# Extra spare TensorE products around the routed sums and the lookup in the second layer's attention loop

A Trainium2 kernel in raw Bass, reviewed for correctness before it was run.

## The reference

~~~python
import numpy as np
import jax
import jax.numpy as jnp
def _softmax(x, axis=-1):
    return jax.nn.softmax(x, axis=axis)
def _gelu(x):
    return jax.nn.gelu(x, approximate=True)
def _silu(x):
    return jax.nn.silu(x)
def _sigmoid(x):
    return jax.nn.sigmoid(x)
def _layernorm(x, axis=-1, eps=1e-05):
    m = jnp.mean(x, axis=axis, keepdims=True)
    v = jnp.var(x, axis=axis, keepdims=True)
    return (x - m) / jnp.sqrt(v + eps)
def _scatter_add(tgt, idx, src, axis=0):
    return tgt.at[idx].add(src)
def _segment_sum(src, seg, n):
    return jax.ops.segment_sum(src, seg, n)
kernel_name = 'mk_seq_preln_d2_jaxref_r8_dfd815'
def setup_inputs(seed: int=0):
    np.random.seed(seed)
    _w = jnp.asarray
    def _L0_attn_setup():
        import jax, jax.numpy as jnp
        import numpy as np
        import math
        HID_DIM = 128
        NUM_HEADS = 8
        QK_DIM = HID_DIM // 8
        key = jax.random.key(seed)
        ks = jax.random.split(key, 7)
        B, M, C = (4, 256, HID_DIM)
        gain = math.sqrt(2.0)
        def xavier(k, fan_in, fan_out):
            std = gain * math.sqrt(2.0 / (fan_in + fan_out))
            a = math.sqrt(3.0) * std
            return jax.random.uniform(k, (fan_out, fan_in), jnp.float32, -a, a)
        x = jax.random.normal(ks[0], (B, M, C), jnp.float32)
        Wq = xavier(ks[1], C, QK_DIM)
        Wk = xavier(ks[2], C, QK_DIM)
        Wv = xavier(ks[3], C, C)
        bq = jnp.zeros((QK_DIM,), jnp.float32)
        bk = jnp.zeros((QK_DIM,), jnp.float32)
        bv = jnp.zeros((C,), jnp.float32)
        gamma = jnp.zeros((1,), jnp.float32)
        return {'x': x, 'Wq': Wq, 'bq': bq, 'Wk': Wk, 'bk': bk, 'Wv': Wv, 'bv': bv, 'gamma': gamma}
    _L0_attn_in = _L0_attn_setup()
    def _L0_ffn_setup():
        import jax, jax.numpy as jnp
        import numpy as np
        E, D, H, K, SH = (64, 128, 96, 6, 192)
        ROUTED_SCALE = 2.5
        key = jax.random.key(seed)
        ks = jax.random.split(key, 9)
        s = 0.02
        return {'hidden_states': jax.random.normal(ks[0], (1, 512, D), jnp.float32), 'gate_w': jax.random.normal(ks[1], (D, E), jnp.float32) * s, 'gate_bias': jax.random.normal(ks[2], (E,), jnp.float32) * s, 'all_gate_proj': jax.random.normal(ks[3], (E, D, H), jnp.float32) * s, 'all_up_proj': jax.random.normal(ks[4], (E, D, H), jnp.float32) * s, 'all_down_proj': jax.random.normal(ks[5], (E, H, D), jnp.float32) * s, 'sh_gate': jax.random.normal(ks[6], (D, SH), jnp.float32) * s, 'sh_up': jax.random.normal(ks[7], (D, SH), jnp.float32) * s, 'sh_down': jax.random.normal(ks[8], (SH, D), jnp.float32) * s}
    _L0_ffn_in = _L0_ffn_setup()
    def _L1_attn_setup():
        import jax, jax.numpy as jnp
        import numpy as np
        EMBED_DIM = 128
        NUM_HEADS = 8
        NUM_POINTS = 4
        B, N = (4, 1024)
        key = jax.random.key(seed)
        ks = jax.random.split(key, 8)
        C, H, P = (EMBED_DIM, NUM_HEADS, NUM_POINTS)
        sc = 1.0 / np.sqrt(C)
        x = jax.random.normal(ks[0], (B, N, C), dtype=jnp.float32)
        W_off = jax.random.normal(ks[1], (C, H * P * 2), dtype=jnp.float32) * sc
        b_off = jax.random.normal(ks[2], (H * P * 2,), dtype=jnp.float32) * 0.1
        W_attn = jax.random.normal(ks[3], (C, H * P), dtype=jnp.float32) * sc
        b_attn = jax.random.normal(ks[4], (H * P,), dtype=jnp.float32) * 0.1
        W_out = jax.random.normal(ks[5], (C, C), dtype=jnp.float32) * sc
        b_out = jax.random.normal(ks[6], (C,), dtype=jnp.float32) * 0.1
        return {'x': x, 'W_off': W_off, 'b_off': b_off, 'W_attn': W_attn, 'b_attn': b_attn, 'W_out': W_out, 'b_out': b_out}
    _L1_attn_in = _L1_attn_setup()
    def _L1_ffn_setup():
        import jax, jax.numpy as jnp
        import numpy as np
        TOP_K = 2
        key = jax.random.key(seed)
        k1, k2, k3, k4 = jax.random.split(key, 4)
        B, S, H, I, E = (2, 256, 128, 512, 8)
        return {'hidden_states': jax.random.normal(k1, (B, S, H), jnp.float32), 'gate_w': jax.random.normal(k2, (E, H), jnp.float32) * 0.02, 'gate_up_proj': jax.random.normal(k3, (E, 2 * I, H), jnp.float32) * 0.02, 'down_proj': jax.random.normal(k4, (E, H, I), jnp.float32) * 0.02}
    _L1_ffn_in = _L1_ffn_setup()
    _d = {'L0_attn_x': _L0_attn_in['x'], 'L0_attn_Wq': _L0_attn_in['Wq'], 'L0_attn_bq': _L0_attn_in['bq'], 'L0_attn_Wk': _L0_attn_in['Wk'], 'L0_attn_bk': _L0_attn_in['bk'], 'L0_attn_Wv': _L0_attn_in['Wv'], 'L0_attn_bv': _L0_attn_in['bv'], 'L0_attn_gamma': _L0_attn_in['gamma'], 'L0_ffn_gate_w': _L0_ffn_in['gate_w'], 'L0_ffn_gate_bias': _L0_ffn_in['gate_bias'], 'L0_ffn_all_gate_proj': _L0_ffn_in['all_gate_proj'], 'L0_ffn_all_up_proj': _L0_ffn_in['all_up_proj'], 'L0_ffn_all_down_proj': _L0_ffn_in['all_down_proj'], 'L0_ffn_sh_gate': _L0_ffn_in['sh_gate'], 'L0_ffn_sh_up': _L0_ffn_in['sh_up'], 'L0_ffn_sh_down': _L0_ffn_in['sh_down'], 'L1_attn_W_off': _L1_attn_in['W_off'], 'L1_attn_b_off': _L1_attn_in['b_off'], 'L1_attn_W_attn': _L1_attn_in['W_attn'], 'L1_attn_b_attn': _L1_attn_in['b_attn'], 'L1_attn_W_out': _L1_attn_in['W_out'], 'L1_attn_b_out': _L1_attn_in['b_out'], 'L1_ffn_gate_w': _L1_ffn_in['gate_w'], 'L1_ffn_gate_up_proj': _L1_ffn_in['gate_up_proj'], 'L1_ffn_down_proj': _L1_ffn_in['down_proj']}
    _x0 = _d['L0_attn_x']
    _d['L0_attn_x'] = jax.random.normal(jax.random.fold_in(jax.random.key(seed), 1), (1, 2048, 128), dtype=_x0.dtype)
    del _x0
    return _d
def reference(L0_attn_x, L0_attn_Wq, L0_attn_bq, L0_attn_Wk, L0_attn_bk, L0_attn_Wv, L0_attn_bv, L0_attn_gamma, L0_ffn_gate_w, L0_ffn_gate_bias, L0_ffn_all_gate_proj, L0_ffn_all_up_proj, L0_ffn_all_down_proj, L0_ffn_sh_gate, L0_ffn_sh_up, L0_ffn_sh_down, L1_attn_W_off, L1_attn_b_off, L1_attn_W_attn, L1_attn_b_attn, L1_attn_W_out, L1_attn_b_out, L1_ffn_gate_w, L1_ffn_gate_up_proj, L1_ffn_down_proj):
    def _L0_attn_ref(x, Wq, bq, Wk, bk, Wv, bv, gamma):
        import jax, jax.numpy as jnp
        import numpy as np
        import math
        HID_DIM = 128
        NUM_HEADS = 8
        QK_DIM = HID_DIM // 8
        B, M, C = x.shape
        H = NUM_HEADS
        dqk = QK_DIM // H
        dv = C // H
        q = (x @ Wq.T + bq).reshape(B, M, H, dqk)
        k = (x @ Wk.T + bk).reshape(B, M, H, dqk)
        v = (x @ Wv.T + bv).reshape(B, M, H, dv)
        scores = jnp.einsum('bmhd,bnhd->bhmn', q, k) / math.sqrt(dqk)
        scores = jnp.where(scores >= 0, scores, 0.2 * scores)
        beta = jax.nn.softmax(scores, axis=-1)
        out = jnp.einsum('bhmn,bnhd->bmhd', beta, v).reshape(B, M, C)
        return gamma * out + x
    def _L0_ffn_ref(hidden_states, gate_w, gate_bias, all_gate_proj, all_up_proj, all_down_proj, sh_gate, sh_up, sh_down):
        import jax, jax.numpy as jnp
        import numpy as np
        E, D, H, K, SH = (64, 128, 96, 6, 192)
        ROUTED_SCALE = 2.5
        orig_shape = hidden_states.shape
        x = hidden_states.reshape(-1, orig_shape[-1])
        T = x.shape[0]
        scores = jax.nn.sigmoid(x @ gate_w)
        _, topk_idx = jax.lax.top_k(scores + gate_bias[None, :], K)
        topk_w = jnp.take_along_axis(scores, topk_idx, axis=1)
        topk_w = topk_w / (topk_w.sum(-1, keepdims=True) + 1e-20) * ROUTED_SCALE
        mask = jnp.zeros((T, E), x.dtype).at[jnp.arange(T)[:, None], topk_idx].set(topk_w)
        def body(acc, expert):
            g, u, d, m = expert
            h = jax.nn.silu(x @ g) * (x @ u)
            return (acc + h @ d * m[:, None], None)
        routed, _ = jax.lax.scan(body, jnp.zeros_like(x), (all_gate_proj, all_up_proj, all_down_proj, mask.T))
        shared = jax.nn.silu(x @ sh_gate) * (x @ sh_up) @ sh_down
        return (routed + shared).reshape(orig_shape)
    def _L1_attn_ref(x, W_off, b_off, W_attn, b_attn, W_out, b_out):
        import jax, jax.numpy as jnp
        import numpy as np
        EMBED_DIM = 128
        NUM_HEADS = 8
        NUM_POINTS = 4
        B, N = (4, 1024)
        Bx, Nx, C = x.shape
        H, P = (NUM_HEADS, NUM_POINTS)
        off = (x @ W_off + b_off).reshape(Bx, Nx, H, P, 2)
        w = jax.nn.softmax((x @ W_attn + b_attn).reshape(Bx, Nx, H, P), axis=-1)
        idx = off[..., 0].astype(jnp.int32)
        idx = jnp.where(idx < 0, idx + C, idx)
        idx = jnp.clip(idx, 0, C - 1)
        x0 = x[:, 0, :]
        g = jnp.take_along_axis(x0, idx.reshape(Bx, -1), axis=1).reshape(Bx, Nx, H, P)
        s = jnp.sum(g * w, axis=(2, 3))
        out = jnp.broadcast_to(s[..., None], (Bx, Nx, C))
        return out @ W_out + b_out
    def _L1_ffn_ref(hidden_states, gate_w, gate_up_proj, down_proj):
        import jax, jax.numpy as jnp
        import numpy as np
        TOP_K = 2
        B, S, H = hidden_states.shape
        E = gate_w.shape[0]
        x = hidden_states.reshape(-1, H)
        T = x.shape[0]
        probs = jax.nn.softmax(x @ gate_w.T, axis=-1)
        w, idx = jax.lax.top_k(probs, TOP_K)
        w = w / jnp.sum(w, axis=-1, keepdims=True)
        combine = jnp.zeros((T, E), x.dtype).at[jnp.arange(T)[:, None], idx].add(w)
        def step(acc, inputs):
            gup, dn, ce = inputs
            g, u = jnp.split(x @ gup.T, 2, axis=-1)
            acc = acc + ce[:, None] * (jax.nn.silu(g) * u @ dn.T)
            return (acc, None)
        out, _ = jax.lax.scan(step, jnp.zeros_like(x), (gate_up_proj, down_proj, combine.T))
        return out.reshape(B, S, H)
    x = L0_attn_x
    x = x + _L0_attn_ref(_layernorm(x, axis=-1), L0_attn_Wq, L0_attn_bq, L0_attn_Wk, L0_attn_bk, L0_attn_Wv, L0_attn_bv, L0_attn_gamma)
    x = x + _L0_ffn_ref(_layernorm(x, axis=-1), L0_ffn_gate_w, L0_ffn_gate_bias, L0_ffn_all_gate_proj, L0_ffn_all_up_proj, L0_ffn_all_down_proj, L0_ffn_sh_gate, L0_ffn_sh_up, L0_ffn_sh_down)
    x = x + _L1_attn_ref(_layernorm(x, axis=-1), L1_attn_W_off, L1_attn_b_off, L1_attn_W_attn, L1_attn_b_attn, L1_attn_W_out, L1_attn_b_out)
    x = x + _L1_ffn_ref(_layernorm(x, axis=-1), L1_ffn_gate_w, L1_ffn_gate_up_proj, L1_ffn_down_proj)
    return x
_drawn_inputs = setup_inputs
def setup_inputs(seed=0):
    import zlib
    import numpy as np
    out = dict(_drawn_inputs(seed))
    spreads = {'L0_attn_bq': (0.0, 0.1), 'L0_attn_bk': (0.0, 0.1), 'L0_attn_bv': (0.0, 0.1)}
    factors = {'L0_ffn_gate_w': 8.0,
     'L0_ffn_gate_bias': 8.0,
     'L0_ffn_all_gate_proj': 8.0,
     'L0_ffn_all_up_proj': 8.0,
     'L0_ffn_all_down_proj': 8.0,
     'L0_ffn_sh_gate': 6.797,
     'L0_ffn_sh_up': 6.567,
     'L0_ffn_sh_down': 7.644,
     'L1_attn_b_attn': 6.478,
     'L1_attn_b_out': 7.775,
     'L1_ffn_gate_w': 8.0,
     'L1_ffn_gate_up_proj': 8.0,
     'L1_ffn_down_proj': 8.0}
    for name, (base, spread) in spreads.items():
        noise = np.random.default_rng([zlib.crc32(name.encode()), seed]).standard_normal(out[name].shape)
        drawn = base * np.exp(spread * noise) if base else spread * noise
        out[name] = jnp.asarray(drawn.astype(out[name].dtype))
    for name, factor in factors.items():
        out[name] = (out[name] * factor).astype(out[name].dtype)
    return out
~~~

## The kernel before

This version passed the check below.

Parts that the change does not touch are left out, as marked.

~~~python
import math
from contextlib import ExitStack
import concourse.bass as bass
import numpy as np
from concourse import mybir
P = 128
T = 2048
NT = T // P
BANK = 512
CH = 512
NC = T // CH
H = 8
DQK, DV = 2, 16
G = 2
HG = H // G
KROWS = 9 * DQK
KSC = KROWS + 3
EPS = 1e-5
E0, TOP0, SCALE0 = 64, 6, 2.5
E1, TOP1 = 8, 2
HP, PT = 32, 4
H0, SH = 96, 192
# ... lines 23 to 25 left out
NXP = 6
NYP = 4
I1 = 512
ROUND = 1.5 * 2.0 ** 23
XW = P + 1 + E1
LK = 2 * HP + E1 + 2
TILES1 = (T * TOP1 + E1 * (P - 1)) // P
BLOCKS1 = E1 * T // P
NXG = 7
NDG = 6
EARLY, LATE = (5, 4, 3), (2, 1, 0)
PAIRS_COPIED = 48
F32_COLS = [("ident", P), ("ksel", 2), ("psel", 2), ("bval", 1), ("aval", 1), ("selx", P), ("amask", 8),
            ("bdmask", 64), ("ones", P), ("selw", 2 * P), ("k16", NT), ("tri", E1 * E1), ("tileno", TILES1), ("tok", NT + 1), ("base0", E0), ("jno", 2)]
BF_COLS = [("identb", P), ("selb", 4 * P), ("sela", 2 * P), ("before", P), ("onesb", P)]
PF_COLS = [("vx", P), ("vy", P), ("rows", 2 * P)]
PB_COLS = [("ud", 2 * P), ("selq", 2 * P), ("selk", 4 * P)]
# ... lines 43 to 48 left out
FC, NF = columns(F32_COLS)
BC, NB = columns(BF_COLS)
PFC, NPF = columns(PF_COLS)
PBC, NPB = columns(PB_COLS)
DIRS = 32
PARTS = 3 * 2 * H * DQK
HIGH_PARTS, MIDDLE_PARTS = (1, 2, 4, 6), (3, 5, 7, 8)
def constants():
# ... lines 57 to 100 left out
    c["k16"] = np.tile(P * np.arange(NT), (P, 1))
    c["tri"] = np.tile(np.tril(np.ones((E1, E1))).reshape(1, -1), (P, 1))
    c["tileno"] = np.tile(np.arange(TILES1), (P, 1))
    c["tok"] = P * np.arange(NT + 1)[None, :] + p[:, None]
    c["base0"] = np.tile(T * np.arange(E0) + 1, (P, 1))
# ... lines 106 to 112 left out
def build(nc, a, out):
    f32, bf16, f32r, i32 = mybir.dt.float32, mybir.dt.bfloat16, mybir.dt.float32r, mybir.dt.int32
    ALU, ACT, AX = mybir.AluOpType, mybir.ActivationFunctionType, mybir.AxisListType
    ds = bass.ds
    zeros_dram = nc.dram_tensor("zeros_scratch", (4, P, P), f32, kind="Internal").ap()
    slots0_dram = nc.dram_tensor("slots0_scratch", (BLOCKS0 + 1, P, P), f32, kind="Internal").ap()
    y0_dram = nc.dram_tensor("y0_scratch", (2 * PAIRS0, P, P), f32, kind="Internal").ap()
    slots_dram = nc.dram_tensor("slots_scratch", (BLOCKS1 + 1, P, XW), f32, kind="Internal").ap()
    sums_dram = [nc.dram_tensor(f"sums_scratch{i}", (T + P, P), f32, kind="Internal").ap() for i in range(2)]
    ctx = ExitStack()
    with ctx:
        def sb(name, shape, dt=f32, stack=ctx):
            return stack.enter_context(nc.sbuf_tensor(name, shape, dt))
        sems = {}
        def sem(name):
            if name not in sems:
                sems[name] = ctx.enter_context(nc.semaphore(name))
            return sems[name]
        CF = sb("CF", [P, NF])
        CB = sb("CB", [P, NB], bf16)
        X = sb("X", [P, NT, P])
        XN = sb("XN", [P, NT, XW])
        XT = sb("XT", [P, T])
        TQ = sb("TQ", [P, CH])
# ... lines 137 to 164 left out
        PS = ctx.enter_context(nc.psum_tensor("PS", [P, 8 * BANK], f32))
# ... lines 166 to 180 left out
        PF = sb("PF", [P, NPF], f32, pre)
        CP = sb("CP", [P, NPB], bf16, pre)
        F = sb("F", [PARTS, T], f32, pre)
        TB = [sb(f"TB{i}", [PARTS, T], bf16, pre) for i in range(2)]
        SPL = sb("SPL", [PARTS + 1, T], bf16, pre)
# ... lines 186 to 190 left out
        VV = sb("VV", [P, G * P], bf16, pre)
        shift = sb("shift", [P, NT], f32, pre)
        MR = sb("MR", [P, G, NT, P], bf16, pre)
# ... lines 194 to 202 left out
        PB = [sb(f"PB{i}", [P, HG, CH], f32, att) for i in range(3)]
        QS = [sb(f"QS{g}", [P, T], bf16, att) for g in range(G)]
        QM = [sb(f"QM{g}", [P, T], bf16, att) for g in range(G)]
        KP = [[sb(f"KP{g}{hp}", [P, T], bf16, att) for hp in range(2)] for g in range(G)]
        VS = sb("VS", [P, NT, H, 32], f32, att)
        OT = [sb(f"OT{g}", [P, CH], f32, att) for g in range(G)]
# ... lines 209 to 211 left out
        XP = [sb(f"XP{i}", [P, 2, P], f32, experts) for i in range(NXP)]
        XQ = [sb(f"XQ{i}", [P, 2 * P], f32, experts) for i in range(2)] + [TQ[:, 0:2 * P]]
        WQ = [sb(f"WQ{i}", [P, 2 * H0], f32, experts) for i in range(6)]
        SP2 = [sb(f"SP{i}", [H0, CH], f32, experts) for i in range(2)]
        HP2 = [sb(f"HP{i}", [H0, CH], f32, experts) for i in range(2)]
        WDQ = [b[:, (2 + k) * P:(3 + k) * P] for b in SP2 + HP2 for k in range(2)]
        YP = [sb(f"YP{i}", [P, 2, P], f32, experts) for i in range(NYP)]
# ... lines 219 to 224 left out
        TSS, TSH = ([sb(f"{name}{i}", [H0, CH], f32, experts) for i in range(2)] for name in ("TSS", "TSH"))
# ... lines 226 to 238 left out
        GB = sb("GB", [P, NT, TOP0, P], f32, high)
# ... lines 240 to 242 left out
        OL = sb("OL", [P, 4, 2 * HP], f32, lk)
        TS = sb("TS", [P, 2, 4, 3 * HP], f32, lk)
        ix = [sb(f"ix{i}", [P, 4, HP], f32, lk) for i in range(4)]
        lmax = sb("lmax", [P, 4, 8], f32, lk)
        TI = sb("TI", [2 * HP, 2 * CH], bf16, lk)
        TW = sb("TW", [3 * HP, 2 * CH], f32, lk)
        OH = [sb(f"OH{i}", [P, CH], f32, lk) for i in range(4)]
        WE = [sb(f"WE{i}", [P, CH], f32, lk) for i in range(2)]
        AW = [sb(f"AW{i}", [P, CH], f32, lk) for i in range(2)]
        PR = [sb(f"PR{i}", [P, CH], f32, lk) for i in range(2)]
        wT = [PR[0][:, k * P:(k + 1) * P] for k in range(3)]
        SHS, SHH = ([OH[2 * k + i][0:H0, :] for i in range(2)] for k in range(2))
        dx = sb("dx", [P, 8], f32, lk)
        BD = sb("BD", [P, P // 2], f32, lk)
        DG = sb("DG", [P, NDG, TOP0, P], f32, lk)
# ... lines 258 to 262 left out
        MB = sb("MB", [P, NT, E1], bf16, lk)
# ... lines 264 to 289 left out
        XG = [sb(f"XG{i}", [P, XW], f32, sparse) for i in range(NXG)]
        XTT = [sb(f"XTT{i}", [P, P], f32, sparse) for i in range(2)]
        WB = [sb(f"WB{i}", [P, 2 * I1], f32, sparse) for i in range(2)]
        SG = [sb(f"SG{i}", [P, I1], f32, sparse) for i in range(2)]
        HT = [sb(f"HT{i}", [P, I1], f32, sparse) for i in range(2)]
        YO = [sb(f"YO{i}", [P, P], f32, sparse) for i in range(4)]
        hits = sb("hits", [P, 2, E1], f32, sparse)
        wslot = sb("wslot", [P, 4], f32, sparse)
        BS = sb("BS", [P, NT, P], f32, sparse)
# ... lines 299 to 301 left out
        HXY_READY, CORNERS_READY, MR_READY, Q_FINAL, TABLE_COLS, DX_READY, TABLES_READY = 1, 2, 3, 4, 5, 6, 7
        TERMS_AT = (1, 2, 4, 5)
        SHIFT_AT = {1: 3, 3: 6}
        IN_FLIGHT = 3
        GATHERS = [(t, k) for k in EARLY for t in range(NT if k > 3 else NT // 2)]
        EARLY_GATHERS = len(GATHERS)
        GATHERS += [(t, k) for t in range(NT) for k in (LATE if t < NT // 2 else (3,) + LATE)]
        PLACE = {pair: n for n, pair in enumerate(GATHERS)}
        PER_ROUND = 2 * NT
        HALF = CH // 2
        ROUNDS = [(c, g, None) for c in range(NC - 1) for g in range(G)] + [(NC - 1, g, half) for half in range(2) for g in range(G)]
        HALVES = 2 * (NC - 1)
        UNITS = [(rnd, n, hp) for rnd, (c, g, half) in enumerate(ROUNDS) for n in range(NT) for hp in (range(2) if half is None else (0,))]
        ROUND_START = [min(u for u, unit in enumerate(UNITS) if unit[0] == rnd) for rnd in range(len(ROUNDS))] + [len(UNITS)]
        N_PAIRS = len(UNITS)
        SUBS = [(0, 4), (4, 4), (8, 4), (12, 2), (14, 2)]
        NS = len(SUBS)
        PARTS_OF = [(0, 1), (2, 3), (4, 5), (6,), (7,)]
# ... lines 320 to 327 left out
        ACT_RELUS = (14, 25, 27, 31)
        LATE_RELUS = (18, 21, 25)
# ... lines 330 to 464 left out
        def _(pe):
# ... lines 466 to 701 left out
            shared(1, (3, 5), (4, 6))
            shared_down(0, TSH, 7)
            pe.wait_ge(sem("table_ready"), 1)
            shared_down(1, TSH, 2)
            def pair_turned(i):
                pe.wait_ge(sem(f"xp_loaded{i % NXP}"), 32 * (i // NXP + 1))
                if i >= 2:
                    pe.wait_ge(sem("xq_ready"), i - 1)
                if i == 3:
                    nc.tensor.transpose(PS[0:len(EARLY), BANK + 2 * P:BANK + 3 * P], furthest[:, :], ident)
                if i == 5:
                    mm(PS[0:1, BANK + 2 * P:BANK + 2 * P + len(EARLY)], furthest_of[:, :], cf("ident")[0:len(EARLY), 0:len(EARLY)],
                       start=True, stop=True)
                for k in range(2):
                    last = nc.tensor.transpose(PS[:, (i % 2) * BANK + k * P:(i % 2) * BANK + (k + 1) * P], XP[i % NXP][:, k, :], ident)
                last.then_inc(sem("pair_turned"), 1)
            def pair_gates(i):
                pe.wait_ge(sem("xq_ready"), i + 1)
                if i < PAIRS_COPIED:
                    pe.wait_ge(sem("wq_ready"), 4 * i + 3)
                else:
                    pe.wait_ge(sem("wq_even"), i - PAIRS_COPIED + 1)
                    pe.wait_ge(sem("wq_odd"), i - PAIRS_COPIED + 1)
                if i >= 2:
                    pe.wait_ge(sem("pair_hidden"), i - 1)
                for k in range(2):
                    x = slice(k * P, (k + 1) * P)
                    w = WQ[(2 * i + k) % 6]
                    mm(PS[0:H0, (2 + i % 2) * BANK + k * P:(2 + i % 2) * BANK + (k + 1) * P], w[:, 0:H0], XQ[i % 3][:, x],
                       start=True, stop=True)
                    last = mm(PS[0:H0, (4 + i % 2) * BANK + k * P:(4 + i % 2) * BANK + (k + 1) * P], w[:, H0:2 * H0], XQ[i % 3][:, x],
                              start=True, stop=True)
                last.then_inc(sem("pair_gates"), 1)
            experts = ()
            def pair_down(i):
                nonlocal experts
                pe.wait_ge(sem("pair_hidden"), i + 1)
                if i < PAIRS_COPIED:
                    pe.wait_ge(sem("wq_ready"), 4 * i + 4)
                if i >= 2:
                    pe.wait_ge(sem("yp_ready"), i - 1)
                for k in range(2):
                    down = WDQ[(2 * i + k) % 8] if i < PAIRS_COPIED else W0D[:, ds(experts[k][i % 4], 1), :].squeeze(1)
                    last = mm(PS[:, (6 + i % 2) * BANK + k * P:(6 + i % 2) * BANK + (k + 1) * P], HP2[i % 2][:, k * P:(k + 1) * P],
                              down, start=True, stop=True)
                last.then_inc(sem("pair_down"), 1)
                if i + 1 >= PAIRS_COPIED and (i + 1) % 4 == 0 and i + 1 < PAIRS0:
                    experts = [numbers(mybir.EngineType.PE, 0, k, i + 1, 4, E0 - 1) for k in range(2)]
            pe.wait_ge(sem("w0_loaded"), 32)
            pe.wait_ge(sem("table_ready"), 1)
            pair_turned(0)
            pair_turned(1)
            pair_turned(2)
            pe.wait_ge(sem("shared_added"), 2)
            pair_gates(0)
            for i in range(PAIRS0):
                if i + 1 < PAIRS0:
                    pair_gates(i + 1)
                if i + 3 < PAIRS0:
                    pair_turned(i + 3)
                pair_down(i)
            def routed(p):
                pe.wait_ge(sem("weights_spread"), 2 * p + 2)
                if p >= 2:
                    pe.wait_ge(sem("routed_added"), p // 2)
                for t, k in ((t, k) for t in (2 * p, 2 * p + 1) for k in EARLY + LATE):
                    g = PLACE[t, k]
                    pe.wait_ge(sem(f"gathered{g % IN_FLIGHT}"), 16 * (g // IN_FLIGHT + 1))
                    last = mm(routed_sums(t % 4), DG[:, t % NDG, k, :], GB[:, t, k, :], start=(k == EARLY[0]), stop=(k == LATE[-1]),
                              skip_group_check=True)
                last.then_inc(sem("routed_psum"), 1)
            def weight_sums():
                pe.wait_ge(sem("yp_ready"), PAIRS0)
                mm(PS[:, 7 * BANK:7 * BANK + P], cf("ones"), wout[:, :], start=True, stop=True)
                nc.tensor.transpose(PS[:, 7 * BANK + 2 * P:7 * BANK + 3 * P], boutb[:, :], ident).then_inc(sem("prep_psum"), 1)
            def weight_sums_turned():
                pe.wait_ge(sem("prep_ready"), 1)
                nc.tensor.transpose(PS[:, 7 * BANK + P:7 * BANK + 2 * P], cw[:, :], ident).then_inc(sem("prep_psum"), 1)
            def column_sums():
                pe.wait_ge(sem("prep_ready"), 2)
                mm(PS[:, 7 * BANK + 3 * P:7 * BANK + 3 * P + LK], cf("ones"), wr[:, :], start=True, stop=True).then_inc(
                    sem("prep_psum"), 1)
            def router_rows():
                pe.wait_ge(sem("prep_ready"), 3)
                for k in range(2):
                    last = mm(PS[:, 7 * BANK + k * E1:7 * BANK + (k + 1) * E1], wT[k], wr[:, 2 * HP:2 * HP + E1], start=True, stop=True)
                last.then_inc(sem("prep_psum"), 1)
            weight_sums()
            shared(2)
            weight_sums_turned()
            shared(3)
            shared_down(2, SHH, 4)
            column_sums()
            shared_down(3, SHH, 5)
            router_rows()
            routed(0)
            routed(1)
            def spare_products(n):
                for _ in range(n):
                    mm(bank(6), cb("onesb"), cb("selb"), start=True, stop=True)
            def chunk_turned(q):
                pe.wait_ge(sem("routed_added"), q + 1)
                if q >= 2:
                    pe.wait_ge(sem("filled_dve"), 9 * (q - 1))
                for i in range(4):
                    last = nc.tensor.transpose(PS[:, i * P:(i + 1) * P], X[:, 4 * q + i, :], ident)
                last.then_inc(sem("rows_turned"), 1)
            def offsets(q):
                pe.wait_ge(sem("rows_out"), q + 1)
                if q >= 1:
                    pe.wait_ge(sem("ol_taken"), q)
                    pe.wait_ge(sem("filled_act"), 2 * q)
                for i in range(4):
                    last = mm(PS[:, BANK + i * LK:BANK + (i + 1) * LK], XT[:, (4 * q + i) * P:(4 * q + i + 1) * P], wr[:, :],
                              start=True, stop=True)
                last.then_inc(sem("ol_psum"), 1)
            def counts1(q):
                pe.wait_ge(sem("filled_dve"), 9 * min(q + 1, NC - 1) + 4)
                if q >= 1:
                    pe.wait_ge(sem("counts1_out"), q)
                o = PS[:, 3 * BANK:3 * BANK + 4 * E1].rearrange("p (t e) -> p t e", e=E1)
                totals1 = PS[:, 5 * BANK:5 * BANK + E1]
                for t in range(4 * q):
                    mm(o, cb("onesb"), MB[:, t, :].unsqueeze(1).to_broadcast([P, 4, E1]), start=(t == 0), stop=False,
                       skip_group_check=True)
                pe.wait_ge(sem("chosen1"), q + 1)
                mm(o, cb("before"), MB[:, 4 * q:4 * q + 4, :], start=(q == 0), stop=False, skip_group_check=True)
                for i in range(3):
                    last = mm(o[:, i + 1:4, :], cb("onesb"), MB[:, 4 * q + i, :].unsqueeze(1).to_broadcast([P, 3 - i, E1]),
                              start=False, stop=(i == 2), skip_group_check=True)
                last.then_inc(sem("counts1_psum"), 1)
                if q == NC - 1:
                    for t in range(NT):
                        last = mm(totals1, cb("onesb"), MB[:, t, :], start=(t == 0), stop=(t == NT - 1), skip_group_check=True)
                    last.then_inc(sem("single_psum"), 1)
            def tables():
                pe.wait_ge(sem("token_normed"), 1)
                nc.tensor.transpose(PS[:, 7 * BANK:7 * BANK + P], XN[:, 0, 0:P], ident).then_inc(sem("token_turned"), 1)
                pe.wait_ge(sem("single_ready"), DX_READY)
                mm(PS[:, 7 * BANK + P:7 * BANK + P + 8], cf("selx"), dx[:, :], start=True, stop=True).then_inc(sem("single_psum"), 1)
            def weights_turned(q):
                pe.wait_ge(sem("ts_ready"), q + 1)
                for i in range(4):
                    last = nc.tensor.transpose(PS[0:96, 2 * BANK + i * P:2 * BANK + (i + 1) * P], TS[:, q % 2, i, :], ident)
                last.then_inc(sem("ts_psum"), 1)
            FILLS = [("b", 0), ("b", 1), ("b", 2), ("t", 0), ("w", 0), ("b", 3), ("w", 1), ("a", 0), ("r", 0), ("a", 1), ("c", 0), ("r", 1), ("o", 0)]
            def fills(q):
                x = slice(q % 2 * CH, (q % 2 + 1) * CH)
                pe.wait_ge(sem("ti_ready"), 2 * q + 1)
                if q >= 2:
                    pe.wait_ge(sem("counts1_out"), q - 1)
                for kind, i in FILLS:
                    if kind == "c":
                        if q == NC - 1:
                            counts1(q - 1)
                        continue
                    if kind in "to":
                        if q < NC - 1:
                            if kind == "t":
                                chunk_turned(q + 1)
                            else:
                                offsets(q + 1)
                        continue
                    if kind == "w":
                        pe.wait_ge(sem("ti_ready"), 2 * q + 2)
                        mm(bank(2 if i == 0 else 1), cf("selw")[64:96, i * P:(i + 1) * P], TW[64:96, q % 2 * CH:(q % 2 + 1) * CH], start=True,
                           stop=True).then_inc(sem("weights_psum"), 1)
                        continue
                    if kind == "b":
                        if i == 3:
                            pe.wait_ge(sem("filled_dve"), 9 * q + 1)
                        last = mm(bank(3 + i % 3), cb("selb")[0:32, i * P:(i + 1) * P], TI[0:32, x], start=True, stop=True)
                    elif kind == "a":
                        pe.wait_ge(sem("filled_dve"), 9 * q + 2 + i)
                        last = mm(bank(4 + i), cb("sela")[32:64, i * P:(i + 1) * P], TI[32:64, x], start=True, stop=True)
                    else:
                        pe.wait_ge(sem("single_ready"), TABLES_READY)
                        pe.wait_ge(sem("filled_dve"), 9 * q + 2 + 2 * i)
                        if i == 1:
                            pe.wait_ge(sem("filled_act"), 2 * q + 1)
                        elif q < NC - 1:
                            pe.wait_ge(sem("rows_out"), q + 2)
                        o = bank(2 * i)
                        mm(o[0:64, :], BD[:, :], OH[2 * i][:, :], start=True, stop=True, skip_group_check=True)
                        last = mm(o[64:P, :], BD[:, :], OH[2 * i + 1][:, :], start=True, stop=True, skip_group_check=True)
                    last.then_inc(sem("fill_psum"), 1)
            def lookup(q):
                if q >= 1:
                    pe.wait_ge(sem("x_lookup"), q)
                pe.wait_ge(sem("filled_dve"), 9 * q + 9)
                for i in range(4):
                    o = PS[:, 7 * BANK + i:7 * BANK + i + 1]
                    last = mm(o, PR[0][:, i * P:(i + 1) * P], cf("ones", 0, 1), start=True, stop=True, skip_group_check=True)
                last.then_inc(sem("lookup_psum"), 1)
            chunk_turned(0)
            offsets(0)
            tables()
            for q in range(NC):
                if q >= 2:
                    counts1(q - 2)
                if q < NC - 1:
                    routed(2 * q + 2)
                    routed(2 * q + 3)
                else:
                    spare_products(8)
                if q >= 1:
                    lookup(q - 1)
                weights_turned(q)
                fills(q)
            lookup(NC - 1)
            spare_products(10)
            counts1(NC - 1)
            def slots_turned(j):
                pe.wait_ge(sem(f"xg_loaded{j % NXG}"), 16 * (j // NXG + 1))
                if j >= 2:
                    pe.wait_ge(sem("turned_out"), j - 1)
                nc.tensor.transpose(PS[:, (j % 2) * BANK:(j % 2) * BANK + P], XG[j % NXG][:, 0:P], ident).then_inc(sem("turned"), 1)
            def gate_up(j):
                pe.wait_ge(sem("turned_out"), j + 1)
                pe.wait_ge(sem("w_placed"), j + 1)
                if j >= 2:
                    pe.wait_ge(sem("hidden_done"), j - 1)
                for i in range(2):
                    at = (2 + 2 * (j % 2) + i) * BANK
                    for k in range(I1 // P):
                        w = slice(i * I1 + k * P, i * I1 + (k + 1) * P)
                        last = mm(PS[:, at + k * P:at + (k + 1) * P], WB[j % 2][:, w], XTT[j % 2][:, :], start=True, stop=True)
                    last.then_inc(sem("gate_up_done"), 1)
            def down1(j, expert):
                pe.wait_ge(sem("hidden_done"), j + 1)
                if j >= 2:
                    pe.wait_ge(sem("y_taken"), j - 1)
                o = PS[:, (6 + j % 2) * BANK:(6 + j % 2) * BANK + P]
                for k in range(I1 // P):
                    last = mm(o, HT[j % 2][:, k * P:(k + 1) * P], W1D[:, ds(expert, 1), k, :].squeeze(1),
                              start=(k == 0), stop=(k == I1 // P - 1))
                last.then_inc(sem("y_done"), 1)
            pe.wait_ge(sem("w1_loaded"), 32 * E1)
            pe.wait_ge(sem("experts_known"), 1)
            pe.wait_ge(sem("w_placed"), 2)
            spare_products(26)
            slots_turned(0)
            slots_turned(1)
            gate_up(0)
            for j in range(TILES1):
                expert = pe.value_load(tiles1[0:1, 0, j:j + 1], min_val=0, max_val=E1 - 1)
                if j + 1 < TILES1:
                    gate_up(j + 1)
                if j + 2 < TILES1:
                    slots_turned(j + 2)
                down1(j, expert)
        @block.scalar
        def _(act):
            A = nc.scalar.activation
            for q in (1, 3):
                act.dma_start(X[:, 4 * q:4 * q + 4, :], a["x"][q * CH:(q + 1) * CH, :].rearrange("(t p) c -> p t c", p=P)).then_inc(
                    sem(f"rows_in{q}"), 16)
            act.dma_start(CP[:, :].bitcast(f32), a["bits"][:, NB // 2:(NB + NPB) // 2]).then_inc(sem("bits_loaded"), 16)
            act.dma_start(CB[:, :].bitcast(f32), a["bits"][:, 0:NB // 2]).then_inc(sem("bits_loaded"), 16)
            def norm_out(q):
                act.wait_ge(sem("xt_psum"), q + 1)
                nc.scalar.copy(XT[:, q * CH:(q + 1) * CH], bank(q)).then_inc(sem("xt_ready"), 1)
            def high_part(c):
                x = slice(c * CH, (c + 1) * CH)
                act.wait_ge(sem("f_ready"), c + 1)
                nc.scalar.copy(TB[0][:, x], F[:, x]).then_inc(sem("part_ready"), 1)
            def middle_part(c):
                x = slice(c * CH, (c + 1) * CH)
                act.wait_ge(sem("rest1_ready"), c + 1)
                nc.scalar.copy(TB[1][:, x], F[:, x]).then_inc(sem("part_ready"), 1)
            def norm0_act(q):
                act.wait_ge(sem("xn_ready"), q)
                act.wait_ge(sem("norm_terms"), SHIFT_AT[q])
                for t in range(4 * q, 4 * q + 4):
                    last = A(XN[:, t, 0:P], X[:, t, :], ACT.Identity, bias=shift[:, t:t + 1], scale=rstd[:, t:t + 1])
                last.then_inc(sem("xn_ready"), 1)
            def values_out(c):
                act.wait_ge(sem("v_psum"), c + 1)
                if c == 0:
                    act.wait_ge(sem("pool_zero"), 4)
                nc.scalar.copy(VS[:, 4 * c:4 * c + 4, :, 0:DV], bank(c).rearrange("p (t h d) -> p t h d", h=H, d=DV)).then_inc(
                    sem("v_ready"), 1)
            norm0_act(1)
            norm_out(0)
            norm_out(1)
            norm0_act(3)
            norm_out(2)
            high_part(0)
            high_part(1)
            norm_out(3)
            middle_part(0)
            high_part(2)
            middle_part(1)
            high_part(3)
            middle_part(2)
            values_out(0)
            values_out(1)
            middle_part(3)
            values_out(2)
            values_out(3)
            for n in range(24):
                act.wait_ge(sem("spread"), n + 1)
                if n < 8:
                    o, c = QS[n % 2], n // 2
                else:
                    o, c = KP[(n - 8) // 8][(n - 8) // 4 % 2], n % 4
                nc.scalar.copy(o[:, c * CH:(c + 1) * CH], bank(4 + n % 4)).then_inc(sem("copied"), 1)
            act.wait_ge(sem("mrows_psum"), 1)
            nc.scalar.copy(QM[0][:, T // 2:], bank(2, 2)).then_inc(sem("copied"), 1)
            act.wait_ge(sem("mrows_psum"), 2)
            nc.scalar.copy(QM[1][:, 0:T // 2], bank(4, 2)).then_inc(sem("copied"), 1)
            nc.scalar.copy(QM[1][:, T // 2:], bank(6, 2)).then_inc(sem("copied"), 1)
            def sums_out(rnd):
                c, g, half = ROUNDS[rnd]
                act.wait_ge(sem("values_done"), ROUND_START[rnd + 1])
                if c >= 1:
                    act.wait_ge(sem("o_psum"), 2 * c)
                x = slice(0, CH) if half is None else slice(half * HALF, (half + 1) * HALF)
                nc.scalar.copy(OT[g][:, x], PS[:, sums_at(rnd):sums_at(rnd) + x.stop - x.start]).then_inc(sem("sums_taken"), 1)
            def rows_out(s, b):
                t0, n = SUBS[s]
                act.wait_ge(sem("xt_psum"), NC + s + 1)
                nc.scalar.copy(XT[:, t0 * P:(t0 + n) * P], bank(b)[:, 0:n * P]).then_inc(sem("xt_ready"), 1)
            def gates0_out(s, b):
                act.wait_ge(sem("gates0_psum"), s + 1)
                A(sc[:, tiles_of(s), :], PS[:, b * BANK:b * BANK + SUBS[s][1] * E0].rearrange("p (t e) -> p t e", e=E0), ACT.Exp,
                  scale=-1.0).then_inc(sem("gates0_out"), 1)
            for u in range(N_PAIRS):
                rnd, c, g, half, n, hp = pair_of(u)
                r = place_of(u)
                if u + 1 < N_PAIRS and relu_on_act(u + 1):
                    act.wait_ge(sem("scores_done"), u + 2)
                    A(pair_banks(u + 1), pair_banks(u + 1), ACT.Relu, scale=4.0).then_inc(sem("act_relu_done"), 1)
                act.wait_ge(sem("logits_done"), u + 1)
                if u >= 6 and u % 2 == 0:
                    act.wait_ge(sem("values_done"), u - 4)
                if half is None:
                    A(PB[u // 2 % 3][:, 2 * hp:2 * hp + 2, :], pair_banks(u).rearrange("p (j q) -> p j q", j=2),
                      ACT.Exp).then_inc(sem("exp_done"), 1)
                else:
                    A(PB[u // 2 % 3][:, :, (u % 2) * HALF:(u % 2 + 1) * HALF].rearrange("p (h k) q -> p k h q", h=2),
                      pair_banks(u).rearrange("p (k h q) -> p k h q", k=2, h=2), ACT.Exp).then_inc(sem("exp_done"), 1)
                if rnd >= 1 and r == (4 if half is None else 2 if rnd == HALVES else 1):
                    sums_out(rnd - 1)
                if routing_place(u) == 19:
                    rows_out(c - 1, 7)
                if routing_place(u) == 22:
                    gates0_out(c - 1, 7)
                if late_place(u) == 12:
                    rows_out(3, 7)
                if late_place(u) == 15:
                    gates0_out(3, 7)
            sums_out(len(ROUNDS) - 1)
            rows_out(4, 1)
            gates0_out(4, 1)
            def shared_silu(u, gate, silu):
                act.wait_ge(sem("shared_psum"), 2 * u + 1)
                if u >= 2:
                    act.wait_ge(sem("shared_hidden"), u - 1)
                A(silu[u % 2][:, :], bank(gate[u % 2])[0:H0, :], ACT.Silu).then_inc(sem("shared_silu"), 1)
            for u in range(4):
                shared_silu(u, (3, 5), TSS)
            def pair_out(i):
                act.wait_ge(sem("pair_down"), i + 1)
                if i >= NYP:
                    act.wait_ge(sem(f"yp_kept{i % NYP}"), 16 * (i // NYP))
                nc.scalar.copy(YP[i % NYP][:, :, :], PS[:, (6 + i % 2) * BANK:(6 + i % 2) * BANK + 2 * P].rearrange(
                    "p (k d) -> p k d", d=P)).then_inc(sem("yp_ready"), 1)
            blocks = ()
            def odd_in(i):
                nonlocal blocks
                if i % 4 == 0:
                    blocks = numbers(mybir.EngineType.Activation, 1, 1, i, 4, BLOCKS0)
                if i >= NXP:
                    act.wait_ge(sem("pair_turned"), i - NXP + 1)
                act.dma_start(XP[i % NXP][:, 1, :], slots0_dram[ds(blocks[i % 4], 1)].squeeze(0)).then_inc(
                    sem(f"xp_loaded{i % NXP}"), 16)
            experts = ()
            def odd_weights(i):
                nonlocal experts
                if i % 4 == 0:
                    experts = numbers(mybir.EngineType.Activation, 0, 1, i, 4, E0 - 1)
                act.wait_ge(sem("pair_gates"), i - 2)
                nc.scalar.copy(WQ[(2 * i + 1) % 6][:, :], W0GU[:, ds(experts[i % 4], 1), :].squeeze(1)).then_inc(sem("wq_odd"), 1)
            act.wait_ge(sem("table_ready"), 1)
            act.wait_ge(sem("scattered0"), 16 * NT * TOP0)
            for i in range(NXP):
                odd_in(i)
            for i in range(PAIRS0):
                act.wait_ge(sem("pair_gates"), i + 1)
                if i >= 2:
                    act.wait_ge(sem("pair_hidden"), i - 1)
                A(SP2[i % 2][:, 0:2 * P], PS[0:H0, (2 + i % 2) * BANK:(2 + i % 2) * BANK + 2 * P], ACT.Silu).then_inc(
                    sem("pair_silu"), 1)
                if PAIRS_COPIED <= i + 3 < PAIRS0:
                    odd_weights(i + 3)
                if i + NXP < PAIRS0:
                    odd_in(i + NXP)
                if i >= 1:
                    pair_out(i - 1)
            pair_out(PAIRS0 - 1)
            def weights_spread(t):
                if t >= NDG:
                    act.wait_ge(sem("routed_psum"), (t - NDG) // 2 + 1)
                for k in range(TOP0):
                    last = A(DG[:, t % NDG, k, :], cf("ident"), ACT.Identity, scale=wtok[:, t, k:k + 1])
                last.then_inc(sem("weights_spread"), 1)
            act.wait_ge(sem("pair_down"), PAIRS0)
# ... lines 1110 to 1375 left out
        def _(dve):
            v = nc.vector
            TS_, TT, STT = v.tensor_scalar, v.tensor_tensor, v.scalar_tensor_tensor
# ... lines 1379 to 1629 left out
            MATCHES = 3 * NT + 5
# ... lines 1631 to 1678 left out
            def combined(q):
                t = slice(4 * q, 4 * q + 4)
                dve.wait_ge(sem("routed_psum"), 2 * q + 2)
                TT(X[:, t, :], X[:, t, :], routed_sums(0, 4).rearrange("p (t c) -> p t c", c=P), ALU.add).then_inc(sem("routed_added"), 1)
                dve.wait_ge(sem("routed_added"), q + 1)
                for i in range(4 * q, 4 * q + 4):
                    last = v.bn_stats(stats[:, i, :], X[:, i, :])
# ... lines 1686 to 1929 left out
_OUT_SHAPE = (1, T, P)
# ... lines 1931 to 1954 left out
def kernel(**inputs):
# ... lines 1956 to 1959 left out
    for name, v in _layout(inputs).items():
        arrays[f"in_{name}"] = v
        args[name] = nc.dram_tensor(f"in_{name}", v.shape, mybir.dt.float32, kind="ExternalInput").ap()
    out = nc.dram_tensor("out_0", (T, P), mybir.dt.float32, kind="ExternalOutput").ap()
# ... lines 1964 to 1967 left out
~~~

## The change

The loop over the four token chunks has places where TensorE waits for VectorE. The change fills them with spare products whose results nobody uses, so that the array stays busy and its clock is not throttled. From the second chunk on, eight products run before the routed sums, behind a wait on `routed_added`. Another eight (twelve on the last chunk) run after the lookup of the previous chunk, while the next weights are prepared.

~~~diff
--- before.py
+++ after.py
@@ -898,15 +898,17 @@
             tables()
             for q in range(NC):
                 if q >= 2:
                     counts1(q - 2)
+                if q >= 1:
+                    pe.wait_ge(sem("routed_added"), q + 1)
+                    spare_products(8)
                 if q < NC - 1:
                     routed(2 * q + 2)
                     routed(2 * q + 3)
-                else:
-                    spare_products(8)
                 if q >= 1:
                     lookup(q - 1)
+                    spare_products(8 if q < NC - 1 else 12)
                 weights_turned(q)
                 fills(q)
             lookup(NC - 1)
             spare_products(10)
~~~

## The check

The check is the build for the chip, then a run in the instruction-level simulator with its race detector on. The run must end, and the outputs must be finite and agree with the reference within bounds. The ways it can end:

A. it passes
B. a data race: two accesses to the same memory (SBUF, PSUM or DRAM) that nothing orders, a PSUM bank conflict among them
C. a semaphore race: a wait that different increments can meet, or an increment or clear that is not ordered with a wait and can change what the wait sees
D. deadlock or hang: instructions wait on each other for ever, whether the build finds the cycle, the simulator stops, or the run times out
E. NaN or inf turns up in an output or on the way
F. wrong values: finite, but they differ from the reference by more than the check allows
G. a read of memory that was never written or still holds another tile's data, or an access out of bounds
H. the build refuses the kernel: no space, an operand or instruction that the hardware rules do not allow, or a check of the builder such as low-precision accumulation
I. the chip stops the program with an error

## The review, before the run

The only new storage traffic is `mm(bank(6), cb("onesb"), cb("selb"), start=True, stop=True)`. The question is who else owns bank 6 in this loop.

**Owner of bank 6.** The definition of `routed_sums` is left out, but the other banks pin it down.
- `chunk_turned` and the "r" fills use bank 0. `offsets` and "w" use bank 1. `weights_turned`, "w" and "r" use bank 2.
- The "b" and "a" fills and `counts1` use banks 3 to 5. `tables` and `lookup` use bank 7.
- `combined` reads `routed_sums(0, 4).rearrange("p (t c) -> p t c", c=P)`, which is 512 contiguous fp32 columns and so one whole bank. Only bank 6 is left.
- It has a single buffer: `routed_sums(t % 4)` is reused for every chunk, and `routed(p)` waits for `routed_added >= p // 2`.
- In this loop the old code ran spare products only in the `else` branch, when no routed chunk remained.

**First new group, before `routed`.** It waits for `routed_added >= q + 1`, so `combined(q)` has read bank 6.
- For q = 1 this needs `combined(1)`, which needs `routed_psum >= 4`. `routed(0)` to `routed(3)` were issued before, so there is no deadlock.
- q = 2 needs value 3 and q = 3 needs value 4, fed by `routed(5)` and `routed(7)` of the previous trips.
- `chunk_turned(q)` inside the previous `fills` already waited for the same value. This group is safe.

**Second new group, after `lookup(q - 1)`.** This is the place that deserves the least trust.
- At q = 1, `routed(4)` and `routed(5)` have just put chunk 2's sums into bank 6. Then `lookup(0)` runs, then eight products with `start=True` overwrite all 512 columns.
- The reader is `combined(2)`, which waits for `routed_psum >= 6` and increments `routed_added` to 3.
- Before the spare products TensorE has waited for `routed_added >= 2`, for `x_lookup`, and for `filled_dve >= 9` inside `lookup(0)`. None of these names `combined(2)`.
- The first wait for value 3 is in `chunk_turned(2)`, inside `fills(1)`, after the overwrite.
- q = 2 repeats this with `routed(6)`, `routed(7)` and `combined(3)`.
- q = 3 is safe: `routed_added` is already 4.

The exposed accesses are TensorE's write and VectorE's read of the same bank and partitions. The Trainium skill's PSUM page says such an overlap is not arbitrated, raises a collision error and can return wrong data. With no wait between them, a race detector should report the pair.

**What could change the outcome.** VectorE's loop order is left out.
- If `combined(q + 1)` stood before the instruction that brings `filled_dve` to 9q, the lookup's wait could cover it and the change would pass.
- If it stood after a wait on `ts_psum` or `fill_psum`, the overwrite would be ordered before the read and the result would be plain wrong values.
- The natural place is after `ts_ready`, while VectorE waits for the turned weights. There the two accesses are unordered.

**Found safe.**
- `lookup` uses bank 7, so it does not conflict with the spare products.
- The spare operands `onesb` and `selb` are constants loaded long before.
- No increment is added, so semaphore totals are unchanged, and the new wait's values are all reached.
- The 12 products at q = 3 and the later groups of 10 and 26 run after the last routed chunk has been consumed.
- Shapes and dtypes are those of the existing helper. `start=True` with `stop=True` leaves no open group, and each later `routed` tile starts with `start=(k == EARLY[0])`.
- The products are finite and have no reader of their own. They do harm by replacing routed sums.

A repair would wait for `routed_added >= min(q + 2, NC)` before the second group, or move that group to a bank free at that moment.

Chances: A 19%, B 61%, C 1%, D 3%, E 0%, F 14%, G 1%, H 1%, I 0%.

Forecast: B

## The result

The version failed with a data race.

~~~text
PsumBankConflict: PSUM bank conflict (core 0): DVE READ(PS) and the earlier PE WRITE(PS) both use PSUM bank 6, partitions 0-31, and nothing orders them: the earlier instruction is PE instruction #3360 and engine DVE is only synchronized with PE instructions through #3348. Two engines may not access one 2048-byte PSUM bank within the same 32-partition quadrant at the same time, reads included and whether or not their bytes overlap (here partitions 0-127 on PE and 0-127 on DVE): the bank is one single-ported RAM per partition and the hardware does not arbitrate. On trn2 the NEFF runs to completion and NRT reports TRAINIUM_NC_ERROR_TYPE_PSUM_COLLISION (NRT_EXEC_COMPLETED_WITH_ERR, code 1004), a colliding read can return corrupted data and a colliding Activation or DVE write is mostly dropped; measured for every pairing of a PE write, an Activation read or write and a DVE read or write in one block, clean across quadrants and across banks. Order the two with a semaphore wait, or put them on different banks. (neuron-cc's scheduler fences such pairs, in a pass concourse does not run; Tile serializes the accesses to each PSUM bank.)
Prior Instruction I-7051 :  PE Matmult out=[dt.float32@PS_set+3072:[[4096, 128], [1, 512]]] in=[dt.bfloat16@CB_set+128:[[1152, 128], [1, 512]], dt.bfloat16@CB_set+1024:[[1152, 128], [1, 128]]] start_tensor_calc=True stop_tensor_calc=True tile_size=(128, 128) tile_position=(0, 0) 
Current Instruction I-17687 : DVE TensorTensor wait:S[routed_psum]>=6 out=[dt.float32@X_set+1024:[[2048, 128], [1, 512]]] in=[dt.float32@X_set+1024:[[2048, 128], [1, 512]], dt.float32@PS_set+3072:[[4096, 128], [1, 512]]] op=AluOpType.add  update:S[routed_added]++1
~~~

## The repair

A later version passed the same check. Against the failing version:

~~~diff
--- before.py
+++ after.py
@@ -790,21 +790,21 @@
             shared(2)
             weight_sums_turned()
             shared(3)
             shared_down(2, SHH, 4)
             column_sums()
             shared_down(3, SHH, 5)
             router_rows()
             routed(0)
             routed(1)
-            def spare_products(n):
+            def spare_products(n, b=6):
                 for _ in range(n):
-                    mm(bank(6), cb("onesb"), cb("selb"), start=True, stop=True)
+                    mm(bank(b), cb("onesb"), cb("selb"), start=True, stop=True)
             def chunk_turned(q):
                 pe.wait_ge(sem("routed_added"), q + 1)
                 if q >= 2:
                     pe.wait_ge(sem("filled_dve"), 9 * (q - 1))
                 for i in range(4):
                     last = nc.tensor.transpose(PS[:, i * P:(i + 1) * P], X[:, 4 * q + i, :], ident)
                 last.then_inc(sem("rows_turned"), 1)
             def offsets(q):
                 pe.wait_ge(sem("rows_out"), q + 1)
@@ -901,19 +901,19 @@
                     counts1(q - 2)
                 if q >= 1:
                     pe.wait_ge(sem("routed_added"), q + 1)
                     spare_products(8)
                 if q < NC - 1:
                     routed(2 * q + 2)
                     routed(2 * q + 3)
                 if q >= 1:
                     lookup(q - 1)
-                    spare_products(8 if q < NC - 1 else 12)
+                    spare_products(8 if q < NC - 1 else 12, 2)
                 weights_turned(q)
                 fills(q)
             lookup(NC - 1)
             spare_products(10)
             counts1(NC - 1)
             def slots_turned(j):
                 pe.wait_ge(sem(f"xg_loaded{j % NXG}"), 16 * (j // NXG + 1))
                 if j >= 2:
                     pe.wait_ge(sem("turned_out"), j - 1)
~~~

## Which parts matter

Each of these was run through the same check:

- only the part of the repair at lines 799 to 801 (from `def spare_products(n):`) of the failing version: failed with a data race, as before

## Why

**The cause.** The line at fault is the second new group, `spare_products(8 if q < NC - 1 else 12)`, placed directly after `lookup(q - 1)`. The helper writes `mm(bank(6), cb("onesb"), cb("selb"), start=True, stop=True)`, which covers all 512 columns of bank 6. At that point bank 6 holds the routed sums of the next chunk, and VectorE need not have read them yet.

**The instructions in the message.**
- The reader is a VectorE add at `PS_set+3072`. 3072 / 512 = 6, so it reads bank 6.
- Its X operand starts at `X_set+1024`. 1024 / 128 = 8, so it starts at tile 8 and is `combined(2)`, where `4 * q` is 8.
- Its wait is `S[routed_psum]>=6`, which is `2 * q + 2` for q = 2.
- The writer is a PE product into the same 3072 with bf16 inputs from CB, start and stop both true. That is a spare product.

**Which trip.**
1. `routed(p)` increments `routed_psum` once. `routed(0)` and `routed(1)` run before the loop, `routed(2)` and `routed(3)` in trip q = 0, and `routed(4)` and `routed(5)` in trip q = 1. The sixth increment therefore comes from `routed(5)`.
2. In trip q = 1 the first new group runs before `routed(4)`, so the reader's wait for 6 covers it.
3. `lookup(0)` comes next, with four products, and then the second group with eight.
4. In trip q = 2 the first group waits for `routed_added` 3, and `combined(2)` makes that increment, so that group is ordered after the read.

Only the second group of trip q = 1 is left.

The message's numbers fit. VectorE is synchronised through PE #3348 and the conflicting write is #3360, a gap of 12, which is four lookup products plus eight spare ones. This count assumes that waits take no number and that each product takes one.

Before those eight products TensorE has waited for `routed_added` 2 and, in `lookup(0)`, for `filled_dve` 9. No wait orders them against `combined(2)`. The first wait for `routed_added` 3 is `chunk_turned(2)` inside `fills(1)`, which comes later. By the code shown, trip q = 2 exposes `combined(3)` in the same way. In trip q = 3 the first group has already waited for 4, so nothing is exposed.

The fault is more than a shared port. With `start=True` the spare products replace the sums. The message names the PE write as the earlier access, so the add would have taken spare results into X. The run stopped at the conflict, so no values were compared.

**The repair.** The call becomes `spare_products(8 if q < NC - 1 else 12, 2)`, which sends the second group to bank 2. The new parameter `b=6` and `bank(b)` make that possible, but alone they leave every caller on bank 6. That part by itself failed with the same kind of race, so the call is the deciding line.

Bank 2 is free there:
- Its contents from the previous trip's fills are finished with. `lookup(q - 1)` waits for `filled_dve` 9q, and `offsets(q)` at the end of `fills(q - 1)` has waited for `filled_act` 2q.
- The next useful writer of bank 2 is `weights_turned(q)`, later on the same engine.

This cures the fault, because the live sums are no longer written.

The first group, its wait on `routed_added` and the removed `else` branch have nothing to do with the fault. They stay unchanged in the version that passed.

**Not settled.** VectorE's loop order and the code that reads bank 2 are left out, so the freedom of bank 2 rests on those waits and on the passing run. Waiting for `routed_added` before the second group was not run.

## On a chip

The fault can strike there too, depending on timing. The Trainium skill's PSUM page says that a TensorE write and a VectorE read of one bank and quadrant at the same time raise a collision error, status 1004, and that the read can return wrong data. By the code alone, spare products that land before the read without overlapping it would replace the routed sums with no error at all; neither outcome was run on a chip.

## The review in hindsight

The review was right, and the deciding step was asking who owns bank 6 at each new call. It deduced from `combined` and the other banks that the routed sums sit there. It then saw that "The first wait for value 3 is in `chunk_turned(2)`, inside `fills(1)`, after the overwrite."

It separated the two new groups correctly and cleared the first one. Its second suggestion, a bank free at that moment, is what the passing version does; its first, a wait on `routed_added`, was not run.

One small slip: it lists a wait for `x_lookup` before the spare products at q = 1. `lookup(0)` skips that wait because of `if q >= 1`, so TensorE had waited for even less than stated. This does not affect the conclusion.

## What to carry to other kernels

Filler work whose result nobody reads still writes a PSUM bank, so check at every new call site who owns that bank at that moment. A helper that was safe where it stood, after the last use of its bank, can overwrite live sums when called between their producer and their consumer. For each such call, find the wait that proves that the bank's last reader is done, and count its value for every trip. A wait placed before the producer says nothing about the consumer of what is produced afterwards.
